# A change to a kernel

A Trainium2 kernel in raw Bass. Each change is traced through the code before it is run; then its result is given, and at the end why.

## The inputs

From the reference program:

~~~python
kernel_name = 'mk_gnn_preln_d4_gnn_r16_60fa2c'
~~~

The reference program's inputs, by name, type and shape:

~~~text
x: float32 [6250, 16]
src: int32 [206250]
dst: int32 [206250]
edge_attr_16: float32 [206250, 16]
edge_attr_8: float32 [206250, 8]
edge_type_90: int32 [206250]
L0_gnn_W1: float32 [16, 32]
L0_gnn_b1: float32 [32]
L0_gnn_W2: float32 [32, 16]
L0_gnn_b2: float32 [16]
L1_gnn_W_msg: float32 [16, 256]
L1_gnn_b_msg: float32 [256]
L1_gnn_W_attn: float32 [16, 256]
L1_gnn_b_attn: float32 [256]
L2_gnn_Ws: float32 [16, 16]
L2_gnn_Wa: float32 [1, 48]
L2_gnn_weight: float32 [30, 16, 16]
L2_gnn_w_comp: float32 [90, 30]
L3_gnn_root_w: float32 [16, 16]
L3_gnn_root_b: float32 [16]
L3_gnn_edge_w: float32 [8, 256]
L3_gnn_edge_b: float32 [256]
~~~

## The kernel

This version passes the check below. Parts that the changes do not touch are left out, as marked.

~~~python
import concourse.bass as bass
from concourse import mybir
from contextlib import ExitStack
N, E, F = 6250, 206250, 16
P = 125
C = E // P
J = N // P
R = 90
NB = 30
D8 = 8
BL = 50
NBL = C // BL
HALF = (NBL - 1) // 2
# ... lines 14 to 20 left out
CH = F * F
ROW = 3 * CH
AR = 35200
KX = 6 * F + 3
TW = F + 1
K9 = D8 + 1
PW = F * K9
BIG = 1e38
FAR = 1.0e6
EPS = 1e-5
# ... lines 31 to 48 stand in the diff
    ALU, ACT, AX = mybir.AluOpType, mybir.ActivationFunctionType, mybir.AxisListType
    X = AX.X
    ctx = ExitStack()
    with ctx:
        def sb(name, shape, dt=f32):
            return ctx.enter_context(nc.sbuf_tensor(name, shape, dt))
        def dram(name, shape, dt=f32):
            return nc.dram_tensor(name, shape, dt).ap()
        sems = {}
        def S(name):
            if name not in sems:
# ... lines 60 to 75 stand in the diff
        h = sb("h", [P, J, F])
# ... lines 77 to 80 left out
        keep = sb("keep", [P, C])
        gate_e = sb("gate_e", [P, C])
# ... lines 83 to 96 left out
        ident = sb("ident", [128, 128])
# ... lines 98 to 102 left out
        small = sb("small", [128, 1060])
# ... lines 104 to 109 left out
        srci = sb("srci", [P, C], i32)
        irel = sb("irel", [P, C], i32)
# ... lines 112 to 118 stand in the diff
        headb = sb("headb", [P, 2 * F])
        arena = sb("arena", [128, AR])
        def ar(a, n):
            return arena[0:P, a:a + n]
        SR = ar(22400, 2 * BL * 2 * F)
        EA = ar(25600, 2 * BL * F)
        def one_hots(L, ats):
            return [ar(at, NG * q * QW // 2).bitcast(bf16).rearrange("p (g c) -> p g c", g=NG)
                    for at, q in zip(ats, CHUNKS[L])]
        def codes(L, ats):
            return [arena[:, at:at + XP[L] * P // 2].bitcast(fp16) for at in ats]
# ... lines 130 to 153 stand in the diff
        XT = arena[0:KX, o:o + 3 * B1 * P // 2].bitcast(bf16).rearrange("p (s c) -> p s c", s=3); o += 3 * B1 * P // 2
        W6 = arena[0:KX, o:o + CH].bitcast(bf16); o += CH
# ... lines 156 to 173 left out
        typi = ar(o, C).bitcast(i32); o += C
# ... lines 175 to 180 left out
        lnum = ar(o, C).bitcast(i32); o += C
        work = ar(o, C).bitcast(i32); o += C
# ... lines 183 to 190 stand in the diff
        XN = ar(8000, J * 48).bitcast(bf16).rearrange("p (j k) -> p j k", k=6 * F)
        NT6 = arena[0:6 * F, 10500:10500 + J * P // 2].bitcast(bf16)
        WR6 = arena[0:6 * F, 13700:13700 + R * TW // 2].bitcast(bf16)
        WRB = arena[0:F, 14500:14500 + 3 * R * TW // 2].bitcast(bf16).rearrange("p (a c) -> p a c", a=3)
        NS = ar(20000, J * 2 * F)
        nodeT = arena[0:F, 22000:22000 + J * P]
        PS = ctx.enter_context(nc.psum_tensor("PS", [128, 4096], f32))
# ... lines 198 to 200 left out
        d_end = dram("d_end", [N, 1], i32)
        d_kr = dram("d_kr", [E, 2])
# ... lines 203 to 208 stand in the diff
        d_nn = dram("d_nn", [N, PW])
        d_run = {k: dram(f"d_run_{k}", [E, WIDTH[k]]) for k in NARROW}
# ... lines 211 to 223 left out
        def blocks(step, half, fori):
            step(0, 0, 0, True)
            step(1, 1, 0, True)
            with fori(1, half) as k:
                step(2 * k, 0, k, False)
                step(2 * k + 1, 1, k, False)
            step(2 * half, 0, half, False)
        def lagged(step, half, fori):
            step(0, 0, 0, True, None)
            step(1, 1, 0, True, (0, 0, 0, True))
            step(2, 0, 1, False, (1, 1, 0, True))
            with fori(1, half - 1) as k:
                step(2 * k + 1, 1, k, False, (2 * k, 0, k, False))
                step(2 * k + 2, 0, k + 1, False, (2 * k + 1, 1, k, False))
            step(2 * half - 1, 1, half - 1, False, (2 * half - 2, 0, half - 1, False))
            step(2 * half, 0, half, False, (2 * half - 1, 1, half - 1, False))
# ... lines 240 to 250 left out
        def _(sp):
# ... lines 252 to 285 left out
            sp.dma_start(nodes(d_end), endpos[:, :]).then_inc(S("d_end"), 16)
# ... lines 287 to 296 stand in the diff
            sp.dma_start(w3[:, 0:PW].rearrange("i (o k) -> i o k", k=K9)[:, :, D8:K9],
                         A["L3_gnn_edge_b"].rearrange("(o i) -> i o", i=F).unsqueeze(2), allow_slow_non_contiguous=True).then_inc(S("l_w3"), 16)
            sp.dma_start(w3[:, PW:PW + F], A["L3_gnn_root_w"]).then_inc(S("l_w3"), 16)
            sp.wait_ge(S("l_w3"), 16 * 10)
            for a in range(LANES):
# ... lines 302 to 315 stand in the diff
                        sp.dma_start(EA[:, s * BL * F:(s + 1) * BL * F],
                                     ea16[:, bass.ds(b * (BL * F), BL * F)]).then_inc(S(f"ea_{s}"), 16)
# ... lines 318 to 335 left out
            for part in range(3):
                sp.dma_start(W6[6 * F + part:6 * F + part + 1, :], W1B[F:F + 1, part, :]).then_inc(S("l_w6"), 16)
            sp.wait_ge(S("wrel"), 1)
            sp.dma_start(d_w.rearrange("a r o -> r a o"), small[0:R, 640:896].rearrange("r (a o) -> r a o", a=F))\
                .then_inc(S("d_w"), 16)
# ... lines 341 to 346 stand in the diff
            sp.wait_ge(S("x6_1"), 16 * (5 * HALF + 2))
            def features(b, s):
                sp.dma_start(XT[:, s, :], d_x6[:, bass.ds(b * (B1 * P), B1 * P)]).then_inc(S(f"soft_x{s}"), 16)
# ... lines 350 to 352 left out
            def put(b, s, a, t, n):
                wide_dma(sp, edges_w(d_soft[a])[:, bass.ds(b * (B1 * CH) + t * CH, n * CH)],
                         XS[:, s, a, t:t + n, :].rearrange("p t c -> p (t c)"), f"soft_s{s}")
            def store(b, s, done):
                sp.wait_ge(S("soft_sum"), (B1 - 1) * b + B1 // 2)
                put(b, s, 1, 0, B1 // 2)
                put(b, s, 2, 0, B1 // 2)
                put(b, s, 0, 0, B1)
                sp.wait_ge(S("soft_done"), done)
                put(b, s, 1, B1 // 2, B1 // 2)
                put(b, s, 2, B1 // 2, B1 // 2)
# ... lines 364 to 402 left out
        def _(gp):
# ... lines 404 to 408 left out
            gp.affine_select(out=ident[:, :], in_=ident[:, :], compare_op=ALU.not_equal, fill=1.0,
                             base=0, pattern=[[-1, 128]], channel_multiplier=1).then_inc(S("id"), 1)
# ... lines 411 to 426 left out
            gp.wait_ge(S("d_end"), 16)
            gp.wait_ge(S("l_fd"), 16)
            gather(head_pos[:, :], d_end, first_dst[:, :], "g_head")
            def narrow(L):
# ... lines 431 to 437 stand in the diff
                w = WIDTH[L]
                gp.wait_ge(S("n_r0"), upto(L, "r0", 16 * (HALF + 1)))
                gp.wait_ge(S("n_r1"), upto(L, "r1", 16 * HALF))
# ... lines 441 to 480 left out
        def _(act):
            def store_runs(L):
                w = WIDTH[L]
                run = edges_w(d_run[L])
                return lambda b, s: act.dma_start(run[:, bass.ds(b * (BL * w), BL * w)],
                                                  SR[:, s * BL * w:(s + 1) * BL * w]).then_inc(S(f"n_r{s}"), 16)
            act.wait_ge(S("l_dst"), 32)
            act.dma_start(first_dst[:, :], edges(A["dst"])[:, 0:1], allow_slow_non_contiguous=True).then_inc(S("l_fd"), 16)
# ... lines 489 to 504 stand in the diff
                if not first:
                    act.wait_ge(S("n_run"), upto("nn", "run", b - 1))
                act.activation(E9[:, s, :, 0:D8], EA[:, s * BL * D8:(s + 1) * BL * D8].rearrange("p (t k) -> p t k", k=D8),
                               ACT.Copy).then_inc(S("n_e9"), 1)
# ... lines 509 to 520 left out
            def picked(L):
                store = store_runs(L)
                x6 = L == "conv1"
# ... lines 524 to 530 stand in the diff
                            act.wait_ge(S("n_run"), upto(L, "run", b - 2))
                        put(L, last[0], last[1])
                    if last and x6:
                        for g in (1, 2, 3, 4):
                            x6_out(*last, g)
                    if last:
                        act.wait_ge(S("n_run"), upto(L, "run", last[0] + 1))
                        store(last[0], last[1])
# ... lines 539 to 545 stand in the diff
                    for g in range(5):
# ... lines 547 to 558 stand in the diff
            for n in range((J + 3) // 4):
# ... lines 560 to 594 left out
            for j in range(J):
                for n in range(2):
                    act.wait_ge(S("rel_mm"), 3 * j + n + 1)
                    if j >= 4:
                        act.wait_ge(S(f"rel_t{j % 4}"), 32 * (j // 4))
# ... lines 600 to 606 stand in the diff
                w = min(4, J - 4 * n) * P
                act.activation(nodeT[:, n * 500:n * 500 + w], PS[0:F, (n % 2) * 512:(n % 2) * 512 + w],
                               ACT.Copy).then_inc(S("t3_ev"), 1)
# ... lines 610 to 620 left out
        def _(pe):
            pe.wait_ge(S("cst"), 1)
            pe.wait_ge(S("id"), 2)
            pe.wait_ge(S("l_w"), 16 * 11)
# ... lines 625 to 642 stand in the diff
                      start=True, stop=True).then_inc(S("wrel_p"), 1)
# ... lines 644 to 673 left out
            def pick(L, b, q, start):
                c0, nq = CHUNKS[L][0], NQ[L]
                i = int(q >= c0)
                at = (q - i * c0) * QW
# ... lines 678 to 683 left out
                for n, g in enumerate((0, NG - 1, *range(1, NG - 1))):
                    w = min(LANES, J - g * LANES) * F
                    for part in range(PARTS):
                        ins = pe.matmul(PS[0:w, 2048 + (q % 3) * 512:2048 + (q % 3) * 512 + QW],
                                        TB[:, part, g * LANES * F:g * LANES * F + w], OH[L][i][:, g, at:at + QW],
# ... lines 689 to 695 stand in the diff
                    lanes = MK[L][:, q % 3, t % Q4 * P:(t % Q4 + 1) * P]
# ... lines 697 to 708 stand in the diff
                def step(b, s, k, first, last):
                    for q in range(nq):
                        pick(L, b, q, not last)
                        if q >= 2:
                            sum_lanes(L, b, q - 2, not last)
                        elif last:
# ... lines 715 to 723 stand in the diff
            pe.wait_ge(S("x6_ev"), 5 * NBL)
            carries("conv1", 0)
# ... lines 726 to 734 left out
            for j in range(J):
                at = 2048 + (j // 32) * 512 + (j % 32) * F
# ... lines 737 to 797 left out
            for j in range(J):
                for n in range(3):
# ... lines 800 to 805 left out
                    pe.matmul(PS[0:P, bank:bank + 510], NT6[:, j * P:(j + 1) * P], WR6[:, n * 510:(n + 1) * 510],
# ... lines 807 to 812 stand in the diff
            pe.wait_ge(S("t3_ev"), (J + 3) // 4)
            for n in range((J + 2) // 3):
                if n >= 2:
                    pe.wait_ge(S("nn_ev"), n - 1)
                for j in range(3 * n, min(3 * n + 3, J)):
                    at = 1024 + (n % 2) * 512 + (j % 3) * (PW + F)
# ... lines 819 to 824 left out
        def _(dve):
            v = nc.vector
            count = [0]
            def link(ins):
                count[0] += 1
                ins.then_inc(S("dve"), 1)
                dve.wait_ge(S("dve"), count[0])
            def bc(ap, n):
                return ap.unsqueeze(2).broadcast_to([ap.shape[0], ap.shape[1], n])
            def mid(ap, n):
                return ap.unsqueeze(1).broadcast_to([ap.shape[0], n, ap.shape[1]])
# ... lines 836 to 861 left out
            link(v.tensor_scalar(pnum, pnum, 16, None, ALU.logical_shift_right))
# ... lines 863 to 876 stand in the diff
            link(v.tensor_tensor(w2v, g2v, bc(ncol[:, :], SUB), ALU.is_lt))
# ... lines 878 to 904 left out
            v.tensor_copy(carryT[0:F, 0:P], small[0:F, 17:18].broadcast_to([F, P])).then_inc(S("wa"), 1)
# ... lines 906 to 916 stand in the diff
            v.tensor_copy(small[0:R, 640:640 + F * F], PS[0:R, 2560:2560 + F * F]).then_inc(S("wrel"), 1)
            v.tensor_scalar(diag[:, :], ident[0:P, 0:P], one_run[:, 0:1], None, ALU.mult).then_inc(S("diag"), 1)
# ... lines 919 to 921 left out
            def norm(name, done):
# ... lines 923 to 933 left out
                if done:
                    ins.then_inc(S(done), 1)
# ... lines 936 to 973 stand in the diff
                dve.wait_ge(S("n_tt"), upto(L, "tt", 1))
                link(v.tensor_copy(small[0:w, 920:920 + P], PS[0:w, 3072:3072 + P]))
                v.tensor_tensor_scan(carryT[0:w, 1:P + 1], runT[0:w, :], small[0:w, 920:920 + P], 0.0,
                                     ALU.mult, ALU.add).then_inc(S("n_cs"), 1)
                dve.wait_ge(S("n_cb"), upto(L, "cb", 1))
                dve.wait_ge(S("n_hg"), upto(L, "hg", 16))
                v.tensor_tensor(headb[:, 0:w], headb[:, 0:w], PS[0:P, 3584:3584 + w], ALU.add).then_inc(S("n_merged"), 1)
                dve.wait_ge(S("n_ns"), upto(L, "ns", 16 * J))
                ns = NS[:, 0:J * w].rearrange("p (j c) -> p j c", j=J)
                link(v.tensor_tensor(ns, ns, bc(has[:, :], w), ALU.mult))
                return ns
            def split_edges(b, s, k, first):
# ... lines 986 to 988 left out
                own = S("n_dve")
# ... lines 990 to 1004 left out
                own_link(v.tensor_tensor(r1, a, mid(gv, BL), ALU.mult))
# ... lines 1006 to 1016 stand in the diff
                    for c in range(lo, hi):
                        ins = v.tensor_scalar(OH[L][i][:, c, :], PI[L][s][0:P, at:at + n], lane[0:P, c:c + 1], None, ALU.is_equal)
                    if hi == NG:
                        ins.then_inc(S("n_oh"), 1)
                def mask(b, s, q, start):
                    dve.wait_ge(S("n_acc"), upto(L, "acc", nq * b + q + 1))
                    if q >= 3:
                        dve.wait_ge(S("n_sum"), upto(L, "sum", nq * b + q - 2))
                    elif not start:
                        dve.wait_ge(S("n_sum"), upto(L, "sum", nq * (b - 1) + nq - 2 + (q - nq) % 3))
                    v.scalar_tensor_tensor(MK[L][:, q % 3, :], LI[L][s][:, q * QW:(q + 1) * QW], lane[:, NG:NG + 1],
                                           PS[:, 2048 + (q % 3) * 512:2048 + (q % 3) * 512 + QW],
# ... lines 1029 to 1035 stand in the diff
                            dve.wait_ge(S("n_run"), upto(L, "run", b))
# ... lines 1037 to 1047 stand in the diff
                        dve.wait_ge(S("n_e9"), b + 1)
                    dve.wait_ge(S("n_sum"), upto(L, "sum", nq * b + (TRI * u + TRI - 1) // Q4 + 1))
                    at = (u % 4) * 512
                    v.tensor_tensor(TM[:, u * TRI * PW:(u + 1) * TRI * PW].rearrange("p (t o k) -> p t o k", t=TRI, k=K9),
                                    PS[0:P, at:at + TRI * PW].rearrange("p (t o k) -> p t o k", t=TRI, k=K9),
                                    E9[:, s, NP[L] + u * TRI:NP[L] + (u + 1) * TRI, :].unsqueeze(2).broadcast_to([P, TRI, F, K9]),
# ... lines 1054 to 1068 stand in the diff
                    if L == "nn" and last:
# ... lines 1070 to 1096 left out
                    if L == "conv1":
# ... lines 1098 to 1103 stand in the diff
                link(v.tensor_copy(TB[:, 0, :], h0))
                link(v.tensor_tensor(t1, h0, TB[:, 0, :], ALU.subtract))
                link(v.tensor_copy(TB[:, 1, :], t1))
# ... lines 1107 to 1118 stand in the diff
            norm("ln1", None)
            v.tensor_tensor(h[:, :, :], h[:, :, :], bc(dinv[:, :], F), ALU.mult).then_inc(S("h_conv1"), 1)
            dve.wait_ge(S("h_conv1"), 1)
            dve.wait_ge(S("d_kr"), 32)
            ns = picked("conv1")
# ... lines 1124 to 1131 left out
            ns = picked("conv2")
# ... lines 1133 to 1227 left out
            for part, m in ((HG, 0), (CB, 1)):
                two = part[:, CH:ROW].rearrange("p (a c) -> p a c", a=2)
# ... lines 1230 to 1236 stand in the diff
                if n < 2:
# ... lines 1238 to 1260 left out
            for j in range(J):
# ... lines 1262 to 1264 left out
                bank = 1024 + ((3 * j + 2) % 6) * 512
# ... lines 1266 to 1272 stand in the diff
            dve.wait_ge(S("rel_nodes"), 1)
# ... lines 1274 to 1278 left out
            ns = picked("nn")
# ... lines 1280 to 1296 left out
~~~

## The check

Each version is built for the chip and then run in the instruction-level simulator with its race detector on. The run must end, and the outputs must be finite and agree with the reference within bounds. A version can fail by a data race, a semaphore race, a deadlock, NaN or inf, wrong values, a read of memory that it has not written, or a refusal by the build. The simulator fills memory that was never written with NaN and refuses most reads of bytes that still belong to an earlier tile.

## Change 1, to the kernel above

~~~diff
--- before.py
+++ after.py
@@ -31,18 +31,21 @@
 NARROW = ("conv1", "conv2", "rel", "nn")
 WIDTH = {"conv1": F, "conv2": F, "rel": 2 * F, "nn": F}
 GROW = {"conv1": F, "conv2": F, "rel": TW, "nn": PW}
-PICKED = ("conv1", "conv2", "nn")
+PICKED = NARROW
 ROOTS = ("deg", "ln1", "ln2", "ln3", "ln4")
 PARTS = 3
 LANES = 8
 NG = (J + LANES - 1) // LANES
 Q4 = 4
-CHUNKS = {"conv1": (3, 3), "conv2": (4, 3), "nn": (3, 3)}
+CHUNKS = {"conv1": (3, 3), "conv2": (4, 3), "rel": (3, 3), "nn": (3, 3)}
 NQ = {L: sum(c) for L, c in CHUNKS.items()}
 XP = {L: Q4 * n for L, n in NQ.items()}
 NP = {L: BL - n for L, n in XP.items()}
 TRI = 3
 NTRI = XP["nn"] // TRI
+NPAIR = XP["rel"] // 2
+HC = XP["rel"] // 2
+PUTS = {"conv1": 1, "conv2": 1, "rel": 2, "nn": 0}
 QW = Q4 * P
 def graph_layers(nc, A, out):
     f32, i32, bf16, fp16 = mybir.dt.float32, mybir.dt.int32, mybir.dt.bfloat16, mybir.dt.float16
@@ -60,16 +63,16 @@
                 sems[name] = ctx.enter_context(nc.semaphore(name))
             return sems[name]
         def pooled(L):
-            return NP[L] if L in PICKED else BL
+            return NP[L]
         def total(L, key):
-            pe = int(L in PICKED)
-            nq = NQ[L] if pe else 0
+            nq = NQ[L]
+            codes = 48 if L == "rel" else 32
             return {"g0": 16 * pooled(L) * (HALF + 1), "g1": 16 * pooled(L) * HALF,
                     "r0": 16 * (HALF + 1), "r1": 16 * HALF, "run": NBL, "hg": 16, "hs": 16,
                     "ns": 16 * J, "merged": 1, "tt": 1, "cs": 1, "cb": 1,
-                    "code0": 32 * (HALF + 1) * pe, "code1": 32 * HALF * pe, "tb": pe,
-                    "oh": 2 * NBL * pe, "acc": nq * NBL, "mk": nq * NBL,
-                    "sum": nq * NBL, "put": NBL * pe}[key]
+                    "code0": codes * (HALF + 1), "code1": codes * HALF, "tb": 1,
+                    "oh": 2 * NBL, "acc": nq * NBL, "mk": nq * NBL,
+                    "sum": nq * NBL, "put": PUTS[L] * NBL}[key]
         def upto(L, key, value):
             return value + sum(total(M, key) for M in NARROW[:NARROW.index(L)])
         x = sb("x", [P, J, F])
@@ -112,7 +115,9 @@
         TB = sb("TB", [P, PARTS, J * F], bf16)
         lane = sb("lane", [128, NG + 1])
         lanei = sb("lanei", [128, 2], i32)
-        fold = sb("fold", [128, F])
+        fold = sb("fold", [128, TW])
+        foldt = sb("foldt", [F, 128])
+        wt = sb("wt", [R, PARTS, CH], bf16)
         foldw = sb("foldw", [128, PW])
         w3 = sb("w3", [F, PW + F])
         carryT = sb("carryT", [128, 128])
@@ -130,24 +135,31 @@
         def masks(at):
             return arena[:, at:at + 3 * QW].rearrange("p (s c) -> p s c", s=3)
         GC = ar(0, 2 * BL * F).rearrange("p (s t w) -> p s t w", s=2, t=BL)
-        GR = ar(0, 2 * BL * TW).rearrange("p (s t w) -> p s t w", s=2, t=BL)
+        GR = ar(0, 2 * NP["rel"] * TW).rearrange("p (s t w) -> p s t w", s=2, t=NP["rel"])
+        HW = ar(900, BL * TW).rearrange("p (t w) -> p t w", t=BL)
+        HS = ar(1760, 2 * XP["rel"] * TW).rearrange("p (s t w) -> p s t w", s=2, t=XP["rel"])
+        TR2 = ar(4940, HC * CH)
+        OT = [arena[0:R, at:at + HC * P // 2].bitcast(bf16) for at in (8012, 8762)]
+        TI = [arena[:, at:at + XP["rel"] * P // 2].bitcast(fp16) for at in (30100, 31600)]
         GN = ar(0, 2 * NP["nn"] * PW).rearrange("p (s t w) -> p s t w", s=2, t=NP["nn"])
         GB = {"conv1": GC, "conv2": GC, "rel": GR, "nn": GN}
         X6 = ar(3200, BL * 50).bitcast(bf16).rearrange("p (c k) -> p c k", k=100)
         X6T = arena[0:KX, 6000:6000 + 2 * B1 * P // 2].bitcast(bf16).rearrange("p (s c) -> p s c", s=2)
         r1 = ar(14400, BL * F).rearrange("p (c f) -> p c f", f=F)
         r2 = ar(15200, BL * F).rearrange("p (c f) -> p c f", f=F)
-        V = ar(14400, BL * 2 * F)
+        V = ar(2580, BL * TW)
+        MR = V[:, 0:BL * F].rearrange("p (t c) -> p t c", t=BL)
+        SC2 = V[:, BL * F:BL * TW]
         TM = ar(8988, XP["nn"] * PW)
         MN = ar(12444, BL * F).rearrange("p (t c) -> p t c", t=BL)
         E9 = ar(13244, 2 * BL * K9).rearrange("p (s t k) -> p s t k", s=2, k=K9)
         OH = {"conv1": one_hots("conv1", (7250, 16000)), "conv2": one_hots("conv2", (7250, 16000)),
-              "nn": one_hots("nn", (14144, 27200))}
+              "rel": one_hots("rel", (9520, 14770)), "nn": one_hots("nn", (14144, 27200))}
         PI = {"conv1": codes("conv1", (27200, 28950)), "conv2": codes("conv2", (27200, 28950)),
-              "nn": codes("nn", (19394, 20894))}
+              "rel": codes("rel", (20020, 25600)), "nn": codes("nn", (19394, 20894))}
         LI = {"conv1": codes("conv1", (30700, 32450)), "conv2": codes("conv2", (30700, 32450)),
-              "nn": codes("nn", (24000, 32450))}
-        MK = {"conv1": masks(1600), "conv2": masks(1600), "nn": masks(7488)}
+              "rel": codes("rel", (27100, 28600)), "nn": codes("nn", (24000, 32450))}
+        MK = {"conv1": masks(1600), "conv2": masks(1600), "rel": masks(3440), "nn": masks(7488)}
         o = 0
         XS = ar(o, 3 * B1 * ROW).rearrange("p (s a t c) -> p s a t c", s=3, a=3, t=B1); o += 3 * B1 * ROW
         GH = ar(o, 3 * B1 * F).rearrange("p (s t f) -> p s t f", s=3, t=B1); o += 3 * B1 * F
@@ -183,8 +195,9 @@
         pval = pnum.bitcast(f32)
         lval = lnum.bitcast(f32)
         CQ = 15
-        codeT = arena[0:C // CQ, o:o + CQ * P].bitcast(fp16).rearrange("q (a c) -> q a c", a=2); o += CQ * P
-        assert o <= 25600, o
+        tval = work.bitcast(f32)
+        codeT = arena[0:C // CQ, o:o + 2 * CQ * P].bitcast(fp16).rearrange("q (a c) -> q a c", a=4); o += 2 * CQ * P
+        assert o <= AR, o
         TR = arena[0:P, 0:4 * R * TW].rearrange("p (s c) -> p s c", s=4)
         TP = arena[0:P, 0:J * (PW + F)].rearrange("p (j c) -> p j c", j=J)
         HT32 = arena[0:2 * F, 0:J * P]
@@ -203,6 +216,7 @@
         d_x6 = dram("d_x6", [KX, C * P], bf16)
         d_pick = dram("d_pick", [C * P], fp16)
         d_lane = dram("d_lane", [C * P], fp16)
+        d_type = dram("d_type", [C * P], fp16)
         d_w = dram("d_w", [F, R, F])
         d_soft = [dram(f"d_soft_{a}", [E, CH]) for a in ("max", "den", "num")]
         d_rel = dram("d_rel", [N * R, TW])
@@ -287,10 +301,10 @@
             sp.wait_ge(S("h_conv1"), 1)
             sp.dma_start(nodes(d_h), flat(h)).then_inc(S("tab_conv1"), 16)
             sp.wait_ge(S("d_kr"), 32)
-            sp.wait_ge(S("code_t"), 8)
-            for a, to in enumerate((d_pick, d_lane)):
+            sp.wait_ge(S("code_t"), 12)
+            for a, to in enumerate((d_pick, d_lane, d_type)):
                 sp.dma_start(to.rearrange("(q c) -> q c", c=CQ * P), codeT[:, a, :]).then_inc(S("d_code"), 16)
-            sp.wait_ge(S("d_code"), 32)
+            sp.wait_ge(S("d_code"), 48)
             for k in range(D8):
                 sp.dma_start(w3[:, 0:PW].rearrange("i (o k) -> i o k", k=K9)[:, :, k:k + 1],
                              A["L3_gnn_edge_w"][k, :].rearrange("(o i) -> i o", i=F).unsqueeze(2), allow_slow_non_contiguous=True).then_inc(S("l_w3"), 16)
@@ -302,14 +316,17 @@
                 sp.dma_start(foldw[a * F:(a + 1) * F, :], w3[:, 0:PW]).then_inc(S("l_w3"), 16)
             def narrow(L):
                 def step(b, s, k, first):
-                    if L in PICKED:
-                        if not first:
-                            sp.wait_ge(S("n_mk"), upto(L, "mk", NQ[L] * (b - 1)))
-                        at, n = b * (BL * P) + NP[L] * P, XP[L] * P
-                        sp.dma_start(PI[L][s], d_pick[bass.ds(at, n)].partition_broadcast(128))\
-                            .then_inc(S(f"n_code{s}"), 16)
-                        sp.dma_start(LI[L][s], d_lane[bass.ds(at, n)].partition_broadcast(128))\
-                            .then_inc(S(f"n_code{s}"), 16)
+                    if L == "rel" and not first:
+                        sp.wait_ge(S("n_ot"), 2 * (b - 1))
+                    elif not first:
+                        sp.wait_ge(S("n_mk"), upto(L, "mk", NQ[L] * (b - 1)))
+                    at, n = b * (BL * P) + NP[L] * P, XP[L] * P
+                    if L == "rel":
+                        sp.dma_start(TI[s], d_type[bass.ds(at, n)].partition_broadcast(128)).then_inc(S(f"n_code{s}"), 16)
+                    sp.dma_start(PI[L][s], d_pick[bass.ds(at, n)].partition_broadcast(128))\
+                        .then_inc(S(f"n_code{s}"), 16)
+                    sp.dma_start(LI[L][s], d_lane[bass.ds(at, n)].partition_broadcast(128))\
+                        .then_inc(S(f"n_code{s}"), 16)
                     if L == "conv1":
                         if not first:
                             sp.wait_ge(S("split"), b - 1)
@@ -341,6 +358,8 @@
             sp.wait_ge(S("d_w"), 16)
             sp.dma_start(wk[:, :].rearrange("i (r c) -> i r c", c=TW)[:, :, 0:F],
                          d_w.rearrange("a r o -> (a r o)").rearrange("(r i o) -> i r o", i=F, o=F)).then_inc(S("l_wk"), 16)
+            sp.dma_start(small[0:R, 640:640 + CH], d_w.rearrange("a r o -> (a r o)").rearrange("(r c) -> r c", c=CH))\
+                .then_inc(S("l_wk"), 16)
             sp.wait_ge(S("h_soft"), 1)
             sp.dma_start(nodes(d_feat), flat(h)).then_inc(S("tab_soft"), 16)
             sp.wait_ge(S("x6_0"), 16 * (5 * HALF + 3))
@@ -431,7 +450,9 @@
                 g = GB[L]
                 for b in range(NBL):
                     s = b % 2
-                    if b >= 2:
+                    if b >= 2 and L == "rel":
+                        gp.wait_ge(S("n_gc"), b - 1)
+                    elif b >= 2:
                         gp.wait_ge(S("n_run"), upto(L, "run", b - 1))
                     for t in range(pooled(L)):
                         gather(g[:, s, t, :], d_tab[L], index[L][:, b * BL + t:b * BL + t + 1], f"n_g{s}")
@@ -489,16 +510,29 @@
             def root(name):
                 act.wait_ge(S("root_var"), ROOTS.index(name) + 1)
                 act.activation(st2[:, :], st1[:, :], ACT.Sqrt).then_inc(S("root_std"), 1)
-            for n in range(8):
+            for n in range(12):
                 act.wait_ge(S("code_p"), n // 4 + 1)
                 w = min(4, CQ - 4 * (n % 4)) * P
-                act.activation(codeT[:, n // 4, (n % 4) * QW:(n % 4) * QW + w], PS[0:C // CQ, n * 512:n * 512 + w], ACT.Copy)\
+                at = n % 8 * 512
+                act.activation(codeT[:, n // 4, (n % 4) * QW:(n % 4) * QW + w], PS[0:C // CQ, at:at + w], ACT.Copy)\
                     .then_inc(S("code_t"), 1)
             root("deg")
             root("ln1")
             def put(L, b, s):
                 act.wait_ge(S("n_sum"), upto(L, "sum", NQ[L] * (b + 1)))
                 act.activation(GC[:, s, NP[L]:BL, :], PS[0:P, 3584:3584 + XP[L] * F].rearrange("p (t f) -> p t f", f=F),
+                               ACT.Copy).then_inc(S("n_put"), 1)
+            def pooled_rows(b, s, k, first):
+                act.wait_ge(S(f"n_g{s}"), upto("rel", f"g{s}", 16 * NP["rel"] * (k + 1)))
+                if not (first and s == 0):
+                    act.wait_ge(S("n_run"), upto("rel", "run", b))
+                act.activation(HW[:, 0:NP["rel"], :], GR[:, s], ACT.Copy).then_inc(S("n_gc"), 1)
+            def put_half(b, s, first, c):
+                act.wait_ge(S("n_sum"), upto("rel", "sum", NQ["rel"] * b + CHUNKS["rel"][0] * (c + 1)))
+                if not first:
+                    act.wait_ge(S("n_run"), upto("rel", "run", b - 1))
+                act.activation(HS[:, s, c * HC:(c + 1) * HC, :],
+                               PS[0:P, 3584 + c * HC * TW:3584 + (c + 1) * HC * TW].rearrange("p (t f) -> p t f", f=TW),
                                ACT.Copy).then_inc(S("n_put"), 1)
             def edge_rows(b, s, k, first):
                 act.wait_ge(S(f"ea_{s}"), 16 * (HALF + 1 - s) + 16 * (k + 1))
@@ -524,7 +558,12 @@
                 def step(b, s, k, first, last):
                     if last and x6:
                         x6_out(*last, 0)
-                    if L == "nn":
+                    if L == "rel" and last:
+                        pooled_rows(*last)
+                        put_half(last[0], last[1], last[3], 1)
+                    if L == "rel":
+                        put_half(b, s, first, 0)
+                    elif L == "nn":
                         edge_rows(b, s, k, first)
                     elif last:
                         if not last[3]:
@@ -539,7 +578,10 @@
                 if L == "nn":
                     act.wait_ge(S("n_tb"), upto(L, "tb", 1))
                 lagged(step, HALF, act.Fori)
-                if L != "nn":
+                if L == "rel":
+                    pooled_rows(NBL - 1, 0, HALF, False)
+                    put_half(NBL - 1, 0, False, 1)
+                elif L != "nn":
                     act.wait_ge(S("n_run"), upto(L, "run", NBL - 2))
                     put(L, NBL - 1, 0)
                 if x6:
@@ -547,12 +589,6 @@
                         x6_out(NBL - 1, 0, HALF, False, g)
                 act.wait_ge(S("n_run"), upto(L, "run", NBL))
                 store(NBL - 1, 0)
-            def narrow(L):
-                store = store_runs(L)
-                def step(b, s, k, first):
-                    act.wait_ge(S("n_run"), upto(L, "run", b + 1))
-                    store(b, s)
-                blocks(step, HALF, act.Fori)
             picked("conv1")
             act.wait_ge(S("x6_0"), 16 * (5 * HALF + 3))
             act.wait_ge(S("x6_1"), 16 * (5 * HALF + 2))
@@ -600,7 +636,7 @@
                     bank = 1024 + ((3 * j + n) % 6) * 512
                     act.activation(TR[:, j % 4, n * 510:(n + 1) * 510], PS[0:P, bank:bank + 510], ACT.Copy)\
                         .then_inc(S("rel_act"), 1)
-            narrow("rel")
+            picked("rel")
             root("ln4")
             for n in range((J + 3) // 4):
                 act.wait_ge(S("t3"), n + 1)
@@ -625,18 +661,21 @@
             pe.wait_ge(S("bnd"), 1)
             pe.matmul(PS[0:P, 0:P], ones[0:1, 0:P], small[0:1, 400:400 + P], start=True, stop=True).then_inc(S("bnd_b"), 1)
             pe.wait_ge(S("code"), 1)
-            for n, t in enumerate((pval, lval)):
+            for n, t in enumerate((pval, lval, tval)):
                 cols = t.rearrange("p (q c) -> p c q", c=CQ)
+                if n == 2:
+                    pe.wait_ge(S("code_t"), 4)
                 for c in range(CQ):
-                    at = n * 2048 + (c // 4) * 512 + (c % 4) * P
+                    at = n % 2 * 2048 + (c // 4) * 512 + (c % 4) * P
                     ins = pe.transpose(PS[0:C // CQ, at:at + P], cols[:, c, :], ident[0:P, 0:P])
                 ins.then_inc(S("code_p"), 1)
-            pe.wait_ge(S("code_t"), 8)
+            pe.wait_ge(S("code_t"), 12)
             pe.wait_ge(S("wa"), 1)
             pe.matmul(PS[0:F, 512:515], small[0:F, 0:F], small[0:F, 16:19], start=True, stop=True)
             pe.matmul(PS[0:P, 1024:1024 + F], carryT[0:F, 0:P], small[0:F, 0:F], start=True, stop=True).then_inc(S("gate_v"), 1)
             pe.wait_ge(S("wa"), 2)
-            pe.matmul(PS[0:P, 1536:1536 + F], carryT[0:F, 0:P], small[0:F, 0:F], start=True, stop=True).then_inc(S("gate_v"), 1)
+            pe.matmul(PS[0:P, 1536:1536 + F], carryT[0:F, 0:P], small[0:F, 0:F], start=True, stop=True)
+            pe.matmul(PS[:, 3584:3585], foldt[:, :], small[0:F, 20:21], start=True, stop=True).then_inc(S("gate_v"), 1)
             pe.transpose(PS[0:NB, 2048:2048 + R], small[0:R, 32:32 + NB], ident[0:R, 0:R]).then_inc(S("wct"), 1)
             pe.wait_ge(S("wct_c"), 1)
             pe.matmul(PS[0:R, 2560:2560 + F * F], small[0:NB, 480:480 + R], small[0:NB, 64:64 + F * F],
@@ -689,7 +728,9 @@
                                         start=n == 0 and part == 0, stop=n == NG - 1 and part == PARTS - 1)
                 ins.then_inc(S("n_acc"), 1)
             def sum_lanes(L, b, q, start):
-                if L != "nn" and q == 0 and not start:
+                if L == "rel" and (q == CHUNKS[L][0] or q == 0 and not start):
+                    pe.wait_ge(S("n_put"), upto(L, "put", 2 * b + q // CHUNKS[L][0]))
+                elif L != "nn" and q == 0 and not start:
                     pe.wait_ge(S("n_put"), upto(L, "put", b))
                 pe.wait_ge(S("n_mk"), upto(L, "mk", NQ[L] * b + q + 1))
                 for t in range(q * Q4, q * Q4 + Q4):
@@ -697,12 +738,26 @@
                     if L == "nn":
                         u = t // TRI
                         if t % TRI == 0 and (u >= 4 or not start):
-                            pe.wait_ge(S("n_pr"), NTRI * b + u - 3)
+                            pe.wait_ge(S("n_pr"), NPAIR * NBL + NTRI * b + u - 3)
                         at = (u % 4) * 512 + (t % TRI) * PW
                         ins = pe.matmul(PS[0:P, at:at + PW], lanes, foldw[:, :], start=True, stop=True)
                     else:
-                        ins = pe.matmul(PS[0:P, 3584 + t * F:3584 + (t + 1) * F], lanes, fold[:, :], start=True, stop=True)
+                        w = GROW[L]
+                        ins = pe.matmul(PS[0:P, 3584 + t * w:3584 + (t + 1) * w], lanes, fold[:, 0:w], start=True, stop=True)
                 ins.then_inc(S("n_sum"), 1)
+            def type_weights(b, j, start):
+                c = int(j >= CHUNKS["rel"][0])
+                if j == c * CHUNKS["rel"][0]:
+                    pe.wait_ge(S("n_ot"), 2 * b + c + 1)
+                for u in (2 * j, 2 * j + 1):
+                    if u >= 4 or not start:
+                        pe.wait_ge(S("n_pr"), NPAIR * b + u - 3)
+                    for t in (2 * u, 2 * u + 1):
+                        at = (u % 4) * 512 + t % 2 * CH
+                        for part in range(PARTS):
+                            ins = pe.matmul(PS[0:P, at:at + CH], OT[c][:, (t - c * HC) * P:(t - c * HC + 1) * P], wt[:, part, :],
+                                            start=part == 0, stop=part == PARTS - 1)
+                    ins.then_inc(S("n_w"), 1)
             def picked(L):
                 pe.wait_ge(S("n_tb"), upto(L, "tb", 1))
                 nq = NQ[L]
@@ -715,9 +770,16 @@
                             sum_lanes(L, last[0], nq - 2 + q, last[0] == 0 if isinstance(last[0], int) else False)
                         if L == "conv1" and last and q < 5:
                             split_tr(*last, q)
+                        if L == "rel" and q >= 4:
+                            type_weights(b, q - 4, not last)
+                        elif L == "rel" and last:
+                            type_weights(last[0], q + 2, last[3] and last[1] == 0)
                 lagged(step, HALF, pe.Fori)
                 for q in (nq - 2, nq - 1):
                     sum_lanes(L, NBL - 1, q, False)
+                if L == "rel":
+                    for j in (2, 3, 4, 5):
+                        type_weights(NBL - 1, j, False)
             picked("conv1")
             for g in range(5):
                 split_tr(NBL - 1, 0, HALF, False, g)
@@ -807,6 +869,7 @@
                               start=True, stop=True).then_inc(S("rel_mm"), 1)
             pe.wait_ge(S("rel_act"), 2 * J)
             pe.wait_ge(S("rel_evd"), J)
+            picked("rel")
             carries("rel", 0)
             node_transposes("t3", "h_nn")
             pe.wait_ge(S("l_w3"), 16 * 18)
@@ -863,14 +926,15 @@
             link(v.scalar_tensor_tensor(lnum, pnum, -float(J), srci[:, :], ALU.mult, ALU.add))
             link(v.tensor_scalar(work, lnum, 3, None, ALU.logical_shift_right))
             v.scalar_tensor_tensor(pval, work, 128.0, pnum, ALU.mult, ALU.add)
-            v.scalar_tensor_tensor(lval, work, -float(LANES), lnum, ALU.mult, ALU.add).then_inc(S("code"), 1)
+            link(v.scalar_tensor_tensor(lval, work, -float(LANES), lnum, ALU.mult, ALU.add))
+            v.tensor_copy(tval, typi).then_inc(S("code"), 1)
             dve.wait_ge(S("iota"), 3)
             link(v.tensor_scalar(lanei[:, 1:2], lanei[:, 0:1], 4, None, ALU.logical_shift_right))
             link(v.tensor_copy(lane[:, 0:1], lanei[:, 0:1]))
             for g in range(1, NG):
                 v.tensor_scalar(lane[:, g:g + 1], lane[:, 0:1], 128.0 * g, None, ALU.add)
             v.tensor_copy(lane[:, NG:NG + 1], lanei[:, 1:2])
-            link(v.tensor_reduce(fold[:, :], ident[:, :].rearrange("p (a f) -> p f a", f=F), X, ALU.add))
+            link(v.tensor_reduce(fold[:, 0:F], ident[:, :].rearrange("p (a f) -> p f a", f=F), X, ALU.add))
             dve.wait_ge(S("g_sub"), 16 * J)
             g2v = g2.rearrange("p (j q) -> p j q", j=J)
             w2v = wide[:, 0:J * SUB].rearrange("p (j q) -> p j q", j=J)
@@ -906,11 +970,14 @@
             dve.wait_ge(S("gate_v"), 1)
             gv = small[0:P, 900:900 + F]
             link(v.tensor_copy(gv, PS[0:P, 1024:1024 + F]))
+            v.tensor_copy(small[0:F, 20:21], PS[0:F, 512:513])
+            v.tensor_copy(foldt[:, :].rearrange("f (a b) -> f a b", a=LANES), mid(ident[0:F, 0:F], LANES))
             link(v.tensor_copy(wk[:, :].rearrange("i (r c) -> i r c", c=TW)[:, :, F],
                                PS[0:F, 512:513].broadcast_to([F, R])))
             v.tensor_copy(carryT[0:F, 0:P], small[0:F, 18:19].broadcast_to([F, P])).then_inc(S("wa"), 1)
             dve.wait_ge(S("gate_v"), 2)
             link(v.tensor_copy(gdst[:, :], PS[0:P, 1536:1536 + F]))
+            link(v.tensor_copy(fold[:, F:TW], PS[:, 3584:3585]))
             dve.wait_ge(S("wct"), 1)
             v.tensor_copy(small[0:NB, 480:480 + R], PS[0:NB, 2048:2048 + R]).then_inc(S("wct_c"), 1)
             dve.wait_ge(S("wrel_p"), 1)
@@ -936,38 +1003,6 @@
                     dve.wait_ge(S(done), 1)
                 else:
                     link(ins)
-            def narrow(L):
-                w = WIDTH[L]
-                g = GB[L]
-                r = SR[:, 0:2 * BL * w].rearrange("p (s t c) -> p s t c", s=2, t=BL)
-                m = V[:, 0:BL * F].rearrange("p (t c) -> p t c", t=BL)
-                sc = V[:, BL * F:BL * F + BL]
-                own = S("n_dve")
-                base = 8 * NBL
-                def step(b, s, k, first):
-                    dve.wait_ge(S(f"n_g{s}"), upto(L, f"g{s}", 16 * BL * (k + 1)))
-                    if not first or b > 0:
-                        dve.wait_ge(S("n_run"), upto(L, "run", b))
-                    if not first:
-                        dve.wait_ge(S(f"n_r{s}"), upto(L, f"r{s}", 16 * k))
-                    if L == "rel":
-                        v.tensor_tensor(sc, g[:, s, :, F], gate_e[:, bass.ds(b * BL, BL)], ALU.add).then_inc(own, 1)
-                        dve.wait_ge(own, base + 2 * b + 1)
-                        v.tensor_tensor(m, g[:, s, :, 0:F], bc(sc, F), ALU.mult).then_inc(own, 1)
-                        dve.wait_ge(own, base + 2 * b + 2)
-                    kb = keep[:, bass.ds(b * BL, BL)]
-                    for f in range(w):
-                        if L == "rel" and f >= F:
-                            data = g[:, s, :, f - F]
-                        else:
-                            data = m[:, :, f]
-                        zero_start = first and s == 0
-                        ins = v.tensor_tensor_scan(r[:, s, :, f], kb, data,
-                                                   0.0 if zero_start else r[:, 1 - s, BL - 1:BL, f], ALU.mult, ALU.add)
-                    ins.then_inc(S("n_run"), 1)
-                    dve.wait_ge(S("n_run"), upto(L, "run", b + 1))
-                blocks(step, HALF, dve.Fori)
-                return node_rows(L)
             def node_rows(L):
                 w = WIDTH[L]
                 link(v.memset(carryT[:, 0:1], 0.0))
@@ -1006,11 +1041,12 @@
                 v.tensor_reduce(gate_e[:, bass.ds(b * BL, BL)], r1, X, ALU.add).then_inc(S("split"), 1)
                 dve.wait_ge(S("split"), b + 1)
             def picked(L):
-                r = SR[:, 0:2 * BL * F].rearrange("p (s t c) -> p s t c", s=2, t=BL)
+                w = WIDTH[L]
+                r = SR[:, 0:2 * BL * w].rearrange("p (s t c) -> p s t c", s=2, t=BL)
                 nq = NQ[L]
                 def one_hot(b, s, k, i, lo, hi):
                     if lo == 0 and i == 0:
-                        dve.wait_ge(S(f"n_code{s}"), upto(L, f"code{s}", 32 * (k + 1)))
+                        dve.wait_ge(S(f"n_code{s}"), upto(L, f"code{s}", (48 if L == "rel" else 32) * (k + 1)))
                     if lo == 0 and (not isinstance(b, int) or b > 0):
                         dve.wait_ge(S("n_acc"), upto(L, "acc", nq * (b - 1) + sum(CHUNKS[L][:i + 1])))
                     at, n = sum(CHUNKS[L][:i]) * QW, CHUNKS[L][i] * QW
@@ -1029,7 +1065,7 @@
                                            ALU.is_equal, ALU.mult).then_inc(S("n_mk"), 1)
                 def scans(b, s, k, first, lo, hi):
                     if lo == 0:
-                        if L != "nn":
+                        if L in ("conv1", "conv2"):
                             dve.wait_ge(S(f"n_g{s}"), upto(L, f"g{s}", 16 * NP[L] * (k + 1)))
                             dve.wait_ge(S("n_put"), upto(L, "put", b + 1))
                         if not first or s == 1:
@@ -1037,11 +1073,16 @@
                         if not first:
                             dve.wait_ge(S(f"n_r{s}"), upto(L, f"r{s}", 16 * k))
                     for f in range(lo, hi):
-                        ins = v.tensor_tensor_scan(r[:, s, :, f], keep[:, bass.ds(b * BL, BL)],
-                                                   MN[:, :, f] if L == "nn" else GC[:, s, :, f],
+                        if L == "nn":
+                            data = MN[:, :, f]
+                        elif L == "rel":
+                            data = MR[:, :, f] if f < F else HW[:, :, f - F]
+                        else:
+                            data = GC[:, s, :, f]
+                        ins = v.tensor_tensor_scan(r[:, s, :, f], keep[:, bass.ds(b * BL, BL)], data,
                                                    0.0 if first and s == 0 else r[:, 1 - s, BL - 1:BL, f],
                                                    ALU.mult, ALU.add)
-                    if hi == F:
+                    if hi == w:
                         ins.then_inc(S("n_run"), 1)
                 def product(b, s, u):
                     if u == 0:
@@ -1054,15 +1095,80 @@
                                     ALU.mult).then_inc(S("n_pr"), 1)
                 def messages(b, s, k):
                     n, own = NP[L], S("n_dve")
-                    dve.wait_ge(S("n_pr"), NTRI * (b + 1))
+                    dve.wait_ge(S("n_pr"), NPAIR * NBL + NTRI * (b + 1))
                     v.tensor_reduce(MN[:, n:BL, :], TM.rearrange("p (t o k) -> p t o k", o=F, k=K9), X, ALU.add)
                     dve.wait_ge(S(f"n_g{s}"), upto(L, f"g{s}", 16 * n * (k + 1)))
                     rows = GN[:, s].rearrange("p t (o k) -> p t o k", k=K9)
                     v.tensor_tensor(rows, rows, E9[:, s, 0:n, :].unsqueeze(2).broadcast_to([P, n, F, K9]),
                                     ALU.mult).then_inc(own, 1)
-                    dve.wait_ge(own, 10 * NBL + 2 * b + 1)
+                    dve.wait_ge(own, 12 * NBL + 2 * b + 1)
                     v.tensor_reduce(MN[:, 0:n, :], rows, X, ALU.add).then_inc(own, 1)
-                    dve.wait_ge(own, 10 * NBL + 2 * b + 2)
+                    dve.wait_ge(own, 12 * NBL + 2 * b + 2)
+                def type_hot(b, s, c):
+                    if c or not isinstance(b, int) or b > 0:
+                        dve.wait_ge(S("n_w"), NPAIR * (b - 1) + NPAIR // 2 * (c + 1)) if not isinstance(b, int) or b > 0 else None
+                    v.tensor_scalar(OT[c][:, :], TI[s][0:R, c * HC * P:(c + 1) * HC * P], lane[0:R, 0:1], None, ALU.is_equal)\
+                        .then_inc(S("n_ot"), 1)
+                def relate(b, s, j):
+                    c = int(j >= CHUNKS["rel"][0])
+                    if j == c * CHUNKS["rel"][0]:
+                        dve.wait_ge(S("n_put"), upto(L, "put", 2 * b + c + 1))
+                    if j == CHUNKS["rel"][0]:
+                        dve.wait_ge(S("n_dve"), 8 * NBL + 4 * b + 1)
+                    for u in (2 * j, 2 * j + 1):
+                        dve.wait_ge(S("n_w"), NPAIR * b + u + 1)
+                        at = (u % 4) * 512
+                        to = (2 * u - c * HC) * CH
+                        v.tensor_tensor(TR2[:, to:to + 2 * CH].rearrange("p (t o i) -> p t o i", t=2, i=F),
+                                        PS[0:P, at:at + 2 * CH].rearrange("p (t o i) -> p t o i", t=2, i=F),
+                                        HS[:, s, 2 * u:2 * u + 2, 0:F].unsqueeze(2).broadcast_to([P, 2, F, F]),
+                                        ALU.mult).then_inc(S("n_pr"), 1)
+                def fold_inputs(b, c):
+                    dve.wait_ge(S("n_pr"), NPAIR * b + NPAIR // 2 * (c + 1))
+                    at = NP["rel"] + c * HC
+                    v.tensor_reduce(HW[:, at:at + HC, 0:F], TR2.rearrange("p (t o i) -> p t o i", o=F, i=F), X, ALU.add)\
+                        .then_inc(S("n_dve"), 1)
+                def gate(b, s):
+                    n, own = NP["rel"], S("n_dve")
+                    dve.wait_ge(S("n_gc"), b + 1)
+                    v.tensor_tensor(SC2[:, 0:n], HW[:, 0:n, F], gate_e[:, bass.ds(b * BL, n)], ALU.add)
+                    v.tensor_tensor(SC2[:, n:BL], HS[:, s, :, F], gate_e[:, bass.ds(b * BL + n, BL - n)], ALU.add).then_inc(own, 1)
+                    dve.wait_ge(own, 8 * NBL + 4 * b + 3)
+                    v.tensor_tensor(MR, HW[:, :, 0:F], bc(SC2, F), ALU.mult).then_inc(own, 1)
+                    dve.wait_ge(own, 8 * NBL + 4 * b + 4)
+                def step_rel(b, s, k, first, last):
+                    final = isinstance(b, int) and b == NBL - 1
+                    mask(b, s, 0, not last)
+                    if last:
+                        type_hot(last[0], last[1], 1)
+                        relate(last[0], last[1], 1)
+                    one_hot(b, s, k, 1, 0, 4)
+                    mask(b, s, 1, not last)
+                    if last:
+                        relate(last[0], last[1], 2)
+                        fold_inputs(last[0], 0)
+                    one_hot(b, s, k, 1, 4, NG)
+                    mask(b, s, 2, not last)
+                    type_hot(b, s, 0)
+                    if last:
+                        relate(last[0], last[1], 3)
+                    if not final:
+                        one_hot(b + 1, 1 - s, k + s, 0, 0, 4)
+                    mask(b, s, 3, not last)
+                    if last:
+                        relate(last[0], last[1], 4)
+                    if not final:
+                        one_hot(b + 1, 1 - s, k + s, 0, 4, NG)
+                    mask(b, s, 4, not last)
+                    if last:
+                        relate(last[0], last[1], 5)
+                        fold_inputs(last[0], 1)
+                        gate(last[0], last[1])
+                        scans(*last, 0, 12)
+                    mask(b, s, 5, not last)
+                    relate(b, s, 0)
+                    if last:
+                        scans(*last, 12, w)
                 def step(b, s, k, first, last):
                     final = isinstance(b, int) and b == NBL - 1
                     mask(b, s, 0, not last)
@@ -1098,6 +1204,14 @@
                         split_edges(b, s, k, first)
                 if L == "nn":
                     link(v.memset(E9, 1.0))
+                if L == "rel":
+                    rest = TR2[0:R, 0:CH]
+                    link(v.tensor_copy(rest.rearrange("r (o i) -> r o i", i=F),
+                                       small[0:R, 640:640 + CH].rearrange("r (i o) -> r o i", o=F)))
+                    for part in range(PARTS):
+                        link(v.tensor_copy(wt[:, part, :], rest))
+                        if part < PARTS - 1:
+                            link(v.tensor_tensor(rest, rest, wt[:, part, :], ALU.subtract))
                 h0 = h[:, :, :].rearrange("p j f -> p (j f)")
                 t1 = tmp[:, :, :].rearrange("p j f -> p (j f)")
                 t2 = tmp2[:, :, :].rearrange("p j f -> p (j f)")
@@ -1107,12 +1221,21 @@
                 link(v.tensor_tensor(t2, t1, TB[:, 1, :], ALU.subtract))
                 v.tensor_copy(TB[:, 2, :], t2).then_inc(S("n_tb"), 1)
                 one_hot(0, 0, 0, 0, 0, NG)
-                lagged(step, HALF, dve.Fori)
+                lagged(step_rel if L == "rel" else step, HALF, dve.Fori)
+                if L == "rel":
+                    type_hot(NBL - 1, 0, 1)
+                    relate(NBL - 1, 0, 1)
+                    relate(NBL - 1, 0, 2)
+                    fold_inputs(NBL - 1, 0)
+                    for j in (3, 4, 5):
+                        relate(NBL - 1, 0, j)
+                    fold_inputs(NBL - 1, 1)
+                    gate(NBL - 1, 0)
                 if L == "nn":
                     for u in range(4, NTRI):
                         product(NBL - 1, 0, u)
                     messages(NBL - 1, 0, HALF)
-                scans(NBL - 1, 0, HALF, False, 0, F)
+                scans(NBL - 1, 0, HALF, False, 0, w)
                 dve.wait_ge(S("n_run"), upto(L, "run", NBL))
                 return node_rows(L)
             dve.wait_ge(S("l_x"), 16)
@@ -1230,7 +1353,7 @@
                 link(v.tensor_tensor(two, two, mid(HM[:, m, :], 2), ALU.mult))
             link(v.tensor_tensor(HG[:, CH:ROW], HG[:, CH:ROW], CB[:, CH:ROW], ALU.add))
             v.tensor_copy(HG[:, 0:CH], HM[:, 2, :]).then_inc(S("soft_merged"), 1)
-            dve.wait_ge(S("l_wk"), 16)
+            dve.wait_ge(S("l_wk"), 32)
             for n in range(3):
                 v.tensor_copy(WRB[:, n, :], wk[:, :]).then_inc(S("wk_parts"), 1)
                 dve.wait_ge(S("wk_parts"), n + 1)
@@ -1266,7 +1389,7 @@
                 v.tensor_copy(TR[:, j % 4, 1020:1530], PS[0:P, bank:bank + 510]).then_inc(S("rel_evd"), 1)
             for s in range(4):
                 dve.wait_ge(S(f"rel_t{s}"), 32 * ((J - s + 3) // 4))
-            ns = narrow("rel")
+            ns = picked("rel")
             link(v.tensor_tensor(tmp[:, :, :], ns[:, :, F:2 * F], bc(qf[:, :], F), ALU.mult))
             link(v.tensor_tensor(tmp[:, :, :], tmp[:, :, :], ns[:, :, 0:F], ALU.add))
             v.tensor_tensor(x[:, :, :], x[:, :, :], tmp[:, :, :], ALU.add).then_inc(S("rel_nodes"), 1)
~~~

### Trace

1. Hunks in order.
- Constants: `PICKED = NARROW`, rel `CHUNKS`, `NPAIR`, `HC`, `PUTS`. `total` gets 48 per rel code block and new put totals.
- SBUF: `fold` widened, `foldt` and `wt` added. Arena: new `GR`, `HW`, `HS`, `TR2`, `OT`, `TI`, `V`, and rel `OH`/`PI`/`LI`/`MK`.
- `tval`, a larger `codeT`, and `d_type`.
- SP: a third code array, rel code loads, a reload of `small[0:R, 640:896]`.
- Pool: waits `n_gc`. ACT: 12 evacuations, `pooled_rows`, `put_half`, `picked("rel")`.
- PE: third code transpose, gate column matmul, `type_weights`, `n_pr` offset, `picked("rel")`.
- DVE: `tval`, `foldt`, `fold[:, F:TW]`, `narrow` removed, `step_rel` and its helpers, nn offsets.

2. Constants: C=1650, NBL=33, HALF=16, NG=7, QW=500. For rel NQ=6, XP=24, NP=26, NPAIR=12, HC=12.
The arena in 4-byte words: GR 0–884, HW 900–1750, HS 1760–2576, V 2580–3430, MK 3440–4940, TR2 4940–8012, OT 8012–8762 and 8762–9512, OH 9520–14770 and 14770–20020, PI 20020–21520, SR 22400–25600, PI 25600–27100, LI 27100–30100, TI 30100–33100. Nothing overlaps, and 33100 is below AR=35200.

3. Do these areas meet other phases? TR (0–6120) is under HW, HS, MK and TR2. DVE waits `rel_t{s}` to its full count before `picked("rel")`, so the reads of TR have ended. NT6, WR6 and WRB lie under OH; the matmuls on NT6 and WR6 precede those evacuations, and WRB is only copied into WR6 before them. NS (20000–21600) lies over PI[0]; it is loaded only after all runs are stored, hence after the last mask. SP's wait ahead of its first rel code load, and ahead of the nn loads, is in left-out lines.

4. Code path. PE transposes n=0 to banks 0–3, n=1 to 4–7, n=2 to 0–3 after `code_t` 4. ACT reads `at = n % 8 * 512`, group n//4, after `code_p` n//4+1: n=8..11 reads banks 0–3 after `code_p` 3. PE then waits 12 before bank 1 is reused. SP waits 12, and `d_code` 48. `codeT` needs 4·1875 fp16 = 3750 words, matching `o += 2 * CQ * P`. It may now reach past 25600, under EA, but SP stands at `d_code` 48 before its conv1 loads. `tval` overwrites `work` after the linked `lval` op, so no reader of `work` is left. Types below 90 are exact in fp16.

5. Gate column. `small[0:F, 20:21]` and `foldt` are written before a linked copy and before the second `wa` increment; PE waits `wa` 2. `foldt[f, 16a+b]` is the identity, so the output at p is v[p%16], the fold of the attention vector. `gate_v` still counts 2, on the later matmul; the Trainium skill's TensorE page states that matmuls complete in program order, so bank 3 is ready too. `fold[:, F:TW]` is then linked. Column F of the lane sum is h·v, which equals the table's column F because `wk` broadcasts that vector for every type.

6. Weights. `d_w` flattened as r, (i o) is what `wk` already assumes. `rest` becomes (o i); `wt` takes three bf16 parts with linked subtractions. `relate` multiplies PS (t o i) by HS broadcast over o, and `fold_inputs` reduces i. The reload of `small` follows the `d_w` wait, and DVE waits `l_wk` 32. Whether soft code reuses `small` 640–896 is in left-out lines.

7. Counters. n_code: 48 per block on both sides. SP at b waits `n_ot` 2(b−1), reached by `type_hot(b-2, 1)`, after every mask and one-hot of b−2 on DVE. DVE needs codes of b+1 in step b, after `type_hot(b-1, 1)` has made the count 2b, exactly SP's wait: no cycle. n_dve: conv1 takes 8 per block, rel 4 (fold, fold, score, product), so nn's base is 12·NBL. n_pr: nn begins at 12·33=396 on PE and DVE alike. Put totals 33, 33, 66 fit `put_half`.

8. Deadlock trace, general b. PE order: pick(b,0), sum(b−1,4), weights(b−1,2); pick 1, sum(b−1,5), weights 3; pick 2, sum(b,0), weights 4; pick 3, sum 1, weights 5; pick 4, sum 2, weights(b,0); pick 5, sum 3, weights(b,1).
DVE: mask 0, type_hot(b−1,1), relate 1, mask 1, relate 2, mask 2, type_hot(b,0), relate 3, mask 3, relate 4, mask 4, relate 5, mask 5, relate(b,0).
Weights 2 (u=4,5) needs `n_pr` 12(b−1)+1,2, from relate(b−1,0) in the previous step. Weights 3 needs +3,+4, from relate 1, before mask 1. Weights 4 needs +5,+6 from relate 2; it precedes pick 3, which only mask 3 awaits. Weights 5 needs relate 3, before mask 4 needs pick 4. Weights(b,0) needs 12b−3 and 12b−2, reached during relate 5, before mask 5 needs pick 5.

9. ACT in step b: `pooled_rows(b-1)` needs n_run b−1, `put_half(b-1,1)` needs n_sum 6b, `put_half(b,0)` needs 6b+3, then the store waits n_run b. Does DVE need ACT past that store? relate(b,0) needs put 2b+1, issued before it; `gate(b-1)` needs `n_gc` b, also before. At b=0 no `last` exists; at b=1 `first` skips HS's reuse wait, slot 1 being new. The tail supplies weights 2–5, pooled rows and the second put of block 32.

10. PSUM. Bank 7 holds 24·17=408 columns, one bank. put 0 reads it after sum 2 and PE waits `2 * b + 1` before sum 3; put 1 is awaited before the next sum 0. Banks 0–3 have the `u - 3` wait, 4–6 the older mask waits. Two groups share a type bank in sequence; the second `start` clears bits, not the finished data, as the skill's PSUM page states.

11. Reuse. TR2's second half starts after `8 * NBL + 4 * b + 1`, the first fold. HS is rewritten after n_run b−1, the scans of b−2. HW's pooled rows wait n_run b, and its folded rows wait on `n_pr` for products that DVE issues after the previous scans. GR is refilled after `n_gc` b−1. OT waits: c=0 needs 12(b−1)+6, c=1 needs 12b, each the last matmul on that half. The sum into SC2 and the product into MR wait 4b+3 and 4b+4.

12. Legality. OT [90,125] by wt [90,256] are both bf16 into fp32; lanes [128,125] by fold [128,17] are fp32. No Pool access to PSUM appears. Per-partition growth is 512+1536+4 bytes, small; the total cannot be formed.

13. No fault was found. SP's calls of `narrow` are left out; the old guard `if L in PICKED` makes sense only if rel was already passed to it. The riskiest access is PE's overwrite of banks 0–3 while DVE multiplies, closed by `pe.wait_ge(S("n_pr"), NPAIR * b + u - 3)`. The forecast is a pass, with the residue in unseen arena lifetimes.

Verdict before the run: it passes the check (chance of passing: 80 in 100).

### Result

The version passed the check. It also gave the right result on a Trainium2 chip.

## Why change 1 passed

A near version failed with a data race:

~~~text
RaceCondition: Single-core race (core 0)
WRITE(arena) without proper synchronization with prior op READ(arena) which is DVE instruction #10151, but this WRITE is only synchronized with DVE instructions through #10150.
Prior Instruction I-28371 : DVE TensorReduce wait:S[n_pr]>=6 out=[dt.float32@arena_set+1342:[[35200, 125], [17, 12], [1, 16]]] in=[dt.float32@arena_set+4940:[[35200, 125], [16, 192], [1, 16]]] op=AluOpType.add axis=AxisListType.X  update:S[n_dve]++1
[cut]
~~~

From that version to this one:

~~~diff
--- before.py
+++ after.py
@@ -317,10 +317,10 @@
             def narrow(L):
                 def step(b, s, k, first):
-                    if not first:
+                    if L == "rel" and not first:
+                        sp.wait_ge(S("n_ot"), 2 * (b - 1))
+                    elif not first:
                         sp.wait_ge(S("n_mk"), upto(L, "mk", NQ[L] * (b - 1)))
                     at, n = b * (BL * P) + NP[L] * P, XP[L] * P
                     if L == "rel":
-                        if not first:
-                            sp.wait_ge(S("n_ot"), 2 * (b - 1))
                         sp.dma_start(TI[s], d_type[bass.ds(at, n)].partition_broadcast(128)).then_inc(S(f"n_code{s}"), 16)
                     sp.dma_start(PI[L][s], d_pick[bass.ds(at, n)].partition_broadcast(128))\
@@ -359,4 +359,6 @@
             sp.dma_start(wk[:, :].rearrange("i (r c) -> i r c", c=TW)[:, :, 0:F],
                          d_w.rearrange("a r o -> (a r o)").rearrange("(r i o) -> i r o", i=F, o=F)).then_inc(S("l_wk"), 16)
+            sp.dma_start(small[0:R, 640:640 + CH], d_w.rearrange("a r o -> (a r o)").rearrange("(r c) -> r c", c=CH))\
+                .then_inc(S("l_wk"), 16)
             sp.wait_ge(S("h_soft"), 1)
             sp.dma_start(nodes(d_feat), flat(h)).then_inc(S("tab_soft"), 16)
@@ -1112,4 +1114,6 @@
                     if j == c * CHUNKS["rel"][0]:
                         dve.wait_ge(S("n_put"), upto(L, "put", 2 * b + c + 1))
+                    if j == CHUNKS["rel"][0]:
+                        dve.wait_ge(S("n_dve"), 8 * NBL + 4 * b + 1)
                     for u in (2 * j, 2 * j + 1):
                         dve.wait_ge(S("n_w"), NPAIR * b + u + 1)
@@ -1350,5 +1354,5 @@
             link(v.tensor_tensor(HG[:, CH:ROW], HG[:, CH:ROW], CB[:, CH:ROW], ALU.add))
             v.tensor_copy(HG[:, 0:CH], HM[:, 2, :]).then_inc(S("soft_merged"), 1)
-            dve.wait_ge(S("l_wk"), 16)
+            dve.wait_ge(S("l_wk"), 32)
             for n in range(3):
                 v.tensor_copy(WRB[:, n, :], wk[:, :]).then_inc(S("wk_parts"), 1)
~~~

The easiest place to break is the reuse of `TR2`, which holds one half-block of 12 rows (`HC`). `fold_inputs(b, 0)` reduces it, then `relate(b, s, 3)` writes its second-half products from offset 0, since `to = (2 * u - c * HC) * CH` is 0 at u=6. Both run on DVE.

The line that keeps it right is `dve.wait_ge(S("n_dve"), 8 * NBL + 4 * b + 1)`, taken at `j == CHUNKS["rel"][0]`: the fold's own increment. For b=0 that is 265. `relate(b, s, 0)` reuses `TR2` after `fold_inputs(b-1, 1)`; there `gate` has already waited to `8 * NBL` + 4(b-1)+4.

The near version lacked the line. Its message names as reader I-28371, a TensorReduce waiting `n_pr` >= 6, reading arena+4940 (192 by 16 = 3072 words, all of `TR2`) into +1342, which is 900 + 26·17 in `HW`: the first fold of block 0. The message does not name the writer; it is likely the u=6 product. The rule comes from the message: the checker wants a wait on the read before the write, though both are on one engine. The Trainium skill says a DVE DRAIN does not make a same-engine read-after-write safe; it does not measure this write-after-read order. What the near version would do on a chip is not run.

The trace in hindsight. Step 11 decided it: "TR2's second half starts after `8 * NBL + 4 * b + 1`, the first fold." Step 13 ranked another access, banks 0–3, as riskiest.

Step 8 is false where it says 12b−3 and 12b−2 are "reached during relate 5". `relate` j=4 covers u=8 and 9 and raises `n_pr` to 12(b−1)+10 = 12b−2, so relate 4 reaches them; relate 5 ends at 12b. The no-cycle finding stands.

Steps 3, 6 and 13 leaned on left-out lines: SP's calls of `narrow`, the waits before the code loads, and reuse of `small` 640–896. The simulator pass settles these for that check only; the correct chip result is separate.

To carry over. When a change makes one scratch buffer serve two halves on the same engine, check that the first write of the second half follows a wait that covers the last read of the first half, or an explicit drain; this race detector does not take the engine's program order as that proof.
